# A change to a kernel

A Trainium2 kernel in Tile for eight cores. Each change is traced through the code before it is run; then its result is given, and at the end why.

## The inputs

From the reference program:

~~~python
kernel_name = 'mk_audio_tower_d1_tok_audfeat768_r4_4eade9'
~~~

The reference program's inputs, by name, type and shape, before any split over the cores:

~~~text
x: bfloat16 [128, 125, 192]
L0_tok_gamma: bfloat16 [192]
L0_tok_beta: bfloat16 [192]
L0_tok_w: bfloat16 [192]
L0_tok_b: bfloat16 [1]
L0_attn_w_qkv: bfloat16 [192, 2304]
L0_attn_w_out: bfloat16 [768, 192]
L0_attn_b_out: bfloat16 [192]
L0_ffn_shared_gate: bfloat16 [192, 384]
L0_ffn_shared_up: bfloat16 [192, 384]
L0_ffn_shared_down: bfloat16 [384, 192]
L0_ffn_routed_gate: bfloat16 [3, 192, 384]
L0_ffn_routed_up: bfloat16 [3, 192, 384]
L0_ffn_routed_down: bfloat16 [3, 384, 192]
L0_ffn_router_w: bfloat16 [192, 3]
L0_ffn_routing_bias: bfloat16 [3]
~~~

## The kernel

This version passes the check below.

~~~python
import numpy as np
import ml_dtypes
from contextlib import ExitStack
import concourse.bass as bass
import concourse.tile as tile
from concourse import mybir
BF = mybir.dt.bfloat16
F32 = mybir.dt.float32
I32 = mybir.dt.int32
ACT = mybir.ActivationFunctionType
ALU = mybir.AluOpType
AX = mybir.AxisListType
ET = mybir.EngineType
NB, NT, KP, D = 16, 125, 87, 192
H, DH, E, I = 12, 64, 3, 384
HP = H // 2
INNER = H * DH
BS = [4, 4, 4, 4]
NG = len(BS)
OB = [sum(BS[:g]) for g in range(NG)]
MB = max(BS)
PM = 116
def gt(g):
    return BS[g] * KP
def nch(g):
    return -(-gt(g) // PM)
def cn(g):
    return -(-gt(g) // nch(g))
def c0(g, c):
    return min(c * cn(g), gt(g) - cn(g))
EPS = 1e-5
BIG = 1e26
TAB = "exp_and_others"
TAB0 = "natural_log_exp_and_others"
def input_shard_spec():
    return {"x": (("core_a", "core_b", "hbm"), None, None)}
def kernel(tc, ins, outs):
    nc = tc.nc
    out = outs[0]
    x = ins["x"]
    ident_np = np.eye(128, dtype=np.float32).astype(ml_dtypes.bfloat16)
    iota_np = np.broadcast_to(np.arange(KP, dtype=np.float32), (128, KP)).astype(ml_dtypes.bfloat16)
    cb_np = np.concatenate([ident_np, iota_np], axis=1)
    tri_np = np.where(np.arange(NT)[None, :] < np.arange(128)[:, None], -1e-30, 0.0).astype(np.float32)
    cb_d = nc.inline_tensor(np.ascontiguousarray(cb_np), name="cbf")
    tri_d = nc.inline_tensor(tri_np, name="ctri")
    with ExitStack() as es:
        cp = es.enter_context(tc.sbuf_pool(name="const", bufs=1))
        wk = es.enter_context(tc.sbuf_pool(name="work", bufs=2))
        pp = es.enter_context(tc.psum_pool(name="ps", bufs=8))
        es.enter_context(tc.manual_schedule(engines={ET.PE, ET.Activation, ET.DVE, ET.Pool}))
        TT = nc.vector.tensor_tensor
        STT = nc.vector.scalar_tensor_tensor
        TS = nc.vector.tensor_scalar
        MM = nc.tensor.matmul
        def ps(dtype=F32):
            return pp.tile([128, 512 if dtype == F32 else 1024], dtype, name="bank", tag="bank")
        dma = nc.sync.dma_start
        cb = cp.tile([128, 128 + KP], BF, name="cb")
        tri = cp.tile([128, NT], F32, name="tri")
        x_sb = cp.tile([128, NB, D], BF, name="x_sb")
        gb = cp.tile([128, 3, D], BF, name="gb")
        b0 = cp.tile([128, 1], BF, name="b0")
        xv = x[:, :, :].rearrange("b n d -> n b d")
        def load_x(g):
            dma(out=x_sb[:NT, OB[g]:OB[g] + BS[g], :], in_=xv[:, OB[g]:OB[g] + BS[g], :])
        load_x(0)
        dma(out=gb[:, 0, :], in_=ins["L0_tok_gamma"][:].partition_broadcast(128))
        dma(out=gb[:, 1, :], in_=ins["L0_tok_w"][:].partition_broadcast(128))
        dma(out=cb[:, :], in_=cb_d[:, :])
        dma(out=tri[:, :], in_=tri_d[:, :])
        dma(out=gb[:, 2, :], in_=ins["L0_tok_beta"][:].partition_broadcast(128))
        dma(out=b0[:, :], in_=ins["L0_tok_b"][:].partition_broadcast(128))
        load_x(1)
        wqkv = cp.tile([128, 2, 3 * INNER], BF, name="wqkv")
        dma(out=wqkv[:, 0, :], in_=ins["L0_attn_w_qkv"][0:128, :])
        dma(out=wqkv[64:128, 1, :], in_=ins["L0_attn_w_qkv"][128:192, :])
        load_x(2)
        load_x(3)
        ident = cb[:, 0:128]
        iota = cb[:, 128:128 + KP]
        dma(out=x_sb[NT:NT + 1, :, :], in_=ins["L0_attn_b_out"][:].partition_broadcast(NB).unsqueeze(0))
        wo = cp.tile([128, HP, D], BF, name="wo")
        dma(out=wo[:, :, :], in_=ins["L0_attn_w_out"][:, :].rearrange("(a p) d -> p a d", p=128))
        rw = cp.tile([128, 3, E], BF, name="rw")
        rwd = ins["L0_ffn_router_w"]
        dma(out=rw[:, 0, :], in_=rwd[0:128, :])
        dma(out=rw[0:64, 1, :], in_=rwd[128:192, :])
        dma(out=rw[64:128, 1, :], in_=rwd[0:64, :])
        dma(out=rw[:, 2, :], in_=rwd[64:192, :])
        rb = cp.tile([128, E], BF, name="rb")
        dma(out=rb[:, :], in_=ins["L0_ffn_routing_bias"][:].partition_broadcast(128))
        wgu = cp.tile([128, 2, 2, 4, I], BF, name="wgu")
        for j, nm in enumerate(("gate", "up")):
            s = ins["L0_ffn_shared_" + nm]
            r = ins["L0_ffn_routed_" + nm]
            dma(out=wgu[:, 0, j, 0, :], in_=s[0:128, :])
            dma(out=wgu[0:64, 1, j, 0, :], in_=s[128:192, :])
            dma(out=wgu[:, 0, j, 1:4, :], in_=r[:, 0:128, :].rearrange("e k i -> k e i"))
            dma(out=wgu[0:64, 1, j, 1:4, :], in_=r[:, 128:192, :].rearrange("e k i -> k e i"))
        wd = cp.tile([128, 4, 3, D], BF, name="wd")
        dma(out=wd[:, 0, :, :], in_=ins["L0_ffn_shared_down"][:, :].rearrange("(a p) d -> p a d", p=128))
        dma(out=wd[:, 1:4, :, :].rearrange("p e a d -> p (e a) d"),
            in_=ins["L0_ffn_routed_down"][:, :, :].rearrange("e (a p) d -> p (e a) d", p=128))
        ones = cp.tile([128, 1], BF, name="ones")
        P = cp.tile([128, NB, 2 * PM + KP], BF, name="P")
        V1 = [cp.tile([128, MB, H, DH + 1], BF, name=f"V{i}") for i in range(2)]
        zz = cp.tile([128, NB, H], F32, name="zz")
        am = cp.tile([128, 4], F32, name="am")
        fl = cp.tile([128, 1], F32, name="fl")
        epst = cp.tile([128, 1], F32, name="epst")
        nc.gpsimd.memset(epst[:, :], EPS)
        mhalf = cp.tile([128, MB], F32, name="mhalf")
        nmr = cp.tile([128, NB], F32, name="nmr")
        nc.gpsimd.memset(mhalf[:, :], -0.5)
        nc.gpsimd.memset(P[96:128, 0:BS[0], PM:PM + KP], 1.0)
        nc.vector.memset(wqkv[0:64, 1, :], 0.0)
        nc.vector.memset(V1[0][:, :, :, DH:], 1.0)
        nc.vector.memset(P[:, :, 0:PM], 0.0)
        nc.gpsimd.memset(P[96:128, OB[1]:OB[2], PM:PM + KP], 1.0)
        nc.gpsimd.memset(V1[1][:, :, :, DH:], 1.0)
        nc.gpsimd.memset(ones[:, :], 1.0)
        nc.gpsimd.memset(fl[:, :], 0.0)
        nc.gpsimd.memset(P[:, 0:OB[1], PM + KP:], 0.0)
        nc.gpsimd.memset(P[96:128, OB[2]:, PM:PM + KP], 1.0)
        def fills():
            nc.gpsimd.memset(P[:, OB[1]:, PM + KP:], 0.0)
            nc.gpsimd.memset(wgu[64:128, 1, :, :, :].bitcast(F32), 0.0)
        nc.scalar.preload_act_table_set(TAB0)
        gw = cp.tile([128, D], F32, name="gw")
        junk = cp.tile([128, 2, D], F32, name="junk")
        gsum = cp.tile([128, 1], F32, name="gsum")
        bsum = cp.tile([128, 1], F32, name="bsum")
        csum = cp.tile([128, 1], F32, name="csum")
        xn = cp.tile([128, NB, D], BF, name="xn")
        rank = cp.tile([128, NB], F32, name="rank")
        sc = cp.tile([128, NB], F32, name="sc")
        rstd = cp.tile([128, NB], F32, name="rstd")
        mv = cp.tile([128, NB, 2], F32, name="mv")
        G = [dict() for _ in range(NG)]
        MC = max(nch(g) for g in range(NG))
        def rsqrt(o, var, tmp):
            nc.gpsimd.tensor_scalar(out=tmp, in0=var, scalar1=EPS, scalar2=None, op0=ALU.add)
            nc.gpsimd.tensor_tensor(out=o, in0=tmp, in1=mhalf[:o.shape[0], 0:o.shape[1]], op=ALU.pow)
        ticks = [0]
        due = {}
        def defer(d, f):
            due.setdefault(ticks[0] + d, []).append(f)
        def run(fs):
            for f in fs:
                ticks[0] += 1
                for q in due.pop(ticks[0], []):
                    q()
                f()
        def chain(fs, first=1, per=1):
            for i, f in enumerate(fs):
                defer(first + i // per, f)
        def flush():
            while due:
                ticks[0] += 1
                for q in due.pop(ticks[0], []):
                    q()
        def sel_a(g, per=1):
            bs = range(OB[g], OB[g] + BS[g])
            gs = slice(OB[g], OB[g] + BS[g])
            nb = BS[g]
            n = NT
            dot = wk.tile([128, MB], F32, name="dot")
            st = wk.tile([128, MB, 6], F32, name="st")
            t = wk.tile([128, 6, MB], F32, name="tsm")
            ib = wk.tile([128, MB], I32, name="ib")
            s3 = wk.tile([128, 3, MB], BF, name="s3")
            G[g]["s3"] = s3
            mean, var = mv[:n, gs, 0], mv[:n, gs, 1]
            y, y2, a, u, r, v = (t[:n, i, 0:nb] for i in range(6))
            def bn(i):
                nc.vector.bn_stats(out=st[:n, i, :], in_=x_sb[:n, bs[i], :])
            def ag(i):
                nc.vector.bn_aggr(out=mv[:n, bs[i], :], in_=st[:n, i, :])
            def dt(i):
                STT(out=junk[:n, i % 2], in0=x_sb[:n, bs[i], :], scalar=1.0, in1=gw[:n], op0=ALU.mult, op1=ALU.mult,
                    accum_out=dot[:n, i:i + 1])
            def acts():
                nc.scalar.activation(out=v, in_=var, func=ACT.Ln, bias=epst[:n, 0:1])
                nc.scalar.activation(out=y, in_=v, func=ACT.Exp, scale=-0.5)
            def sq():
                TT(out=y2, in0=y, in1=y, op=ALU.mult)
            def vy():
                STT(out=a, in0=var, scalar=EPS, in1=y2, op0=ALU.add, op1=ALU.mult)
            def wf():
                TS(out=a, in0=a, scalar1=-0.5, scalar2=1.5, op0=ALU.mult, op1=ALU.add)
            def yw():
                TT(out=y, in0=y, in1=a, op=ALU.mult)
            def shift():
                TS(out=ib[:n, 0:nb], in0=v.bitcast(I32), scalar1=1, scalar2=None, op0=ALU.arith_shift_right)
            def magic():
                TS(out=y.bitcast(I32), in0=ib[:n, 0:nb], scalar1=-1, scalar2=0x5f375a86, op0=ALU.mult, op1=ALU.add)
            def ve():
                TS(out=v, in0=var, scalar1=EPS, scalar2=None, op0=ALU.add)
            def cen():
                STT(out=u, in0=mean, scalar=gsum[:n, 0:1], in1=dot[:n, 0:nb], op0=ALU.mult, op1=ALU.add)
            def uy():
                TT(out=u, in0=u, in1=y, op=ALU.mult)
            def fin():
                TT(out=r, in0=u, in1=a, op=ALU.mult)
            def rs():
                TT(out=rstd[:n, gs], in0=y, in1=a, op=ALU.mult)
            def nm():
                STT(out=nmr[:n, gs], in0=mean, scalar=-1.0, in1=rstd[:n, gs], op0=ALU.mult, op1=ALU.mult)
            def sc1():
                TS(out=s3[:n, 0, 0:nb], in0=r, scalar1=csum[:n, 0:1], scalar2=None, op0=ALU.add)
                TS(out=sc[:n, gs], in0=r, scalar1=csum[:n, 0:1], scalar2=None, op0=ALU.add)
            def sc2():
                TT(out=s3[:n, 1, 0:nb], in0=sc[:n, gs], in1=s3[:n, 0, 0:nb], op=ALU.subtract)
                TT(out=v, in0=sc[:n, gs], in1=s3[:n, 0, 0:nb], op=ALU.subtract)
            def sc3():
                TT(out=s3[:n, 2, 0:nb], in0=v, in1=s3[:n, 1, 0:nb], op=ALU.subtract)
            def norm():
                for b in bs:
                    if g == 0:
                        nc.scalar.activation(out=xn[:n, b, :], in_=x_sb[:n, b, :], func=ACT.Identity,
                                             scale=rstd[:n, b:b + 1], bias=nmr[:n, b:b + 1])
                    else:
                        nc.gpsimd.tensor_scalar(out=xn[:n, b, :], in0=x_sb[:n, b, :], scalar1=rstd[:n, b:b + 1],
                                                scalar2=nmr[:n, b:b + 1], op0=ALU.mult, op1=ALU.add)
            def weights():
                STT(out=gw[:], in0=gb[:, 0, :], scalar=1.0, in1=gb[:, 1, :], op0=ALU.mult, op1=ALU.mult, accum_out=gsum[:])
            def bias():
                STT(out=junk[:, 0], in0=gb[:, 2, :], scalar=1.0, in1=gb[:, 1, :], op0=ALU.mult, op1=ALU.mult,
                    accum_out=bsum[:])
                TS(out=gsum[:], in0=gsum[:], scalar1=-1.0, scalar2=None, op0=ALU.mult)
            def both(*f):
                return lambda: [q() for q in f]
            B = lambda i: (lambda: bn(i))
            A = lambda i: (lambda: ag(i))
            T = lambda i: (lambda: dt(i))
            stats = [B(0)] + [both(B(i), A(i - 1)) for i in range(1, nb)]
            if g == 0:
                fs = stats + [weights, A(nb - 1), acts, bias, T(0), lambda: TT(out=csum[:], in0=bsum[:], in1=b0[:], op=ALU.add),
                              T(1), sq, T(2), vy, *([T(3)] if nb > 3 else []), wf, cen, rs, uy, nm, fin, norm, sc1, sc2, sc3]
                for f in fs:
                    f()
                return
            fs = stats + [both(A(nb - 1), T(0)), T(1)]
            if g == 1:
                fs += [both(acts, lambda: nc.scalar.preload_act_table_set(TAB))] + [T(i) for i in range(2, nb)]
            else:
                fs += [both(ve, T(2))] + [T(i) for i in range(3, nb)] + [shift, magic, sq, vy, wf, yw, cen, sq, vy, wf, yw]
            fs += [both(sq, cen), vy, both(wf, uy), both(rs, fin), nm, both(sc1, norm), sc2, sc3]
            chain(fs, per=per)
        def sel_b(g):
            bs = range(OB[g], OB[g] + BS[g])
            n = NT
            s3 = G[g]["s3"]
            sr = [ps() for _ in range(-(-BS[g] // 4))]
            row = lambda i: sr[i // 4][:n, (i % 4) * n:(i % 4 + 1) * n]
            for i, b in enumerate(bs):
                for k in range(3):
                    MM(row(i), lhsT=s3[:n, k, i:i + 1].to_broadcast([n, n]), rhs=ident[:n, :n], start=(k == 0), stop=(k == 2))
            jk = wk.tile([128, 2, NT], BF, name="jk")
            def rk(b, i):
                STT(out=jk[:n, i % 2], in0=row(i), scalar=sc[:n, b:b + 1], in1=tri[:n],
                    op0=ALU.subtract, op1=ALU.is_gt, accum_out=rank[:n, b:b + 1])
            def oh(b):
                TS(out=P[:n, b, PM:PM + KP], in0=iota[:n], scalar1=rank[:n, b:b + 1], scalar2=None, op0=ALU.is_equal)
            for i, b in enumerate(bs):
                rk(b, i)
                if i > 0:
                    oh(b - 1)
            oh(bs[-1])
        def sel_c(g):
            n = NT
            T = gt(g)
            G[g]["xnT"] = xnT = wk.tile([128, 2, MB * KP], BF, name="xnT")
            for k in range(2):
                gx = ps()
                for i in range(BS[g]):
                    b = OB[g] + i
                    MM(gx[:, i * KP:(i + 1) * KP], lhsT=xn[:n, b, k * 64:k * 64 + 128], rhs=P[:n, b, PM:PM + KP],
                       start=True, stop=True)
                if k == 0 or g > 0:
                    nc.scalar.copy(out=xnT[:, k, 0:T], in_=gx[:, 0:T])
                else:
                    nc.vector.tensor_copy(out=xnT[:, k, 0:T], in_=gx[:, 0:T])
        def alloc_qkv(g):
            G[g]["qT"] = wk.tile([128, HP, MB * KP], BF, name="qT")
            G[g]["kT"] = wk.tile([128, HP, MB * KP], BF, name="kT")
            G[g]["oT"] = wk.tile([128, HP, MB * KP], BF, name="oT")
        def qk_unit(g, p):
            xnT = G[g]["xnT"]
            T = gt(g)
            for j in range(2):
                t = ps()
                e0 = j * INNER + p * 128
                for k in range(2):
                    MM(t[:, 0:T], lhsT=wqkv[:, k, e0:e0 + 128], rhs=xnT[:, k, 0:T], start=(k == 0), stop=(k == 1))
                if j == 0:
                    nc.scalar.copy(out=G[g]["qT"][:, p, 0:T], in_=t[:, 0:T])
                else:
                    (nc.scalar.copy if p % 2 else nc.vector.tensor_copy)(out=G[g]["kT"][:, p, 0:T], in_=t[:, 0:T])
        def v_unit(g, b):
            xnT = G[g]["xnT"]
            bs = slice(b * KP, (b + 1) * KP)
            for j in range(2):
                t = ps()
                e0 = 2 * INNER + j * 384
                for k in range(2):
                    MM(t[:KP, 0:384], lhsT=xnT[:, k, bs], rhs=wqkv[:, k, e0:e0 + 384], start=(k == 0), stop=(k == 1))
                nc.scalar.copy(out=V1[g % 2][:KP, b, j * 6:(j + 1) * 6, 0:DH],
                               in_=t[:KP, 0:384].rearrange("p (h d) -> p h d", h=6))
        def qkv_units(g):
            alloc_qkv(g)
            return [lambda p=p: qk_unit(g, p) for p in range(HP)] + [lambda b=b: v_unit(g, b) for b in range(BS[g])]
        def at_r(g, u, mx=False):
            qT, kT = G[g]["qT"], G[g]["kT"]
            b, hf = divmod(u, 2)
            bs = slice(b * KP, (b + 1) * KP)
            w = 3 * KP
            def scores(T, a, bb, start):
                for j in range(3):
                    for par in range(2):
                        r = slice(par * 64, par * 64 + 64)
                        MM(T[par][:KP, j * KP:(j + 1) * KP], lhsT=a[r, hf * 3 + j, bs], rhs=bb[r, hf * 3 + j, bs],
                           start=start, stop=True, skip_group_check=not start)
            if mx:
                S = [ps(), ps()]
                scores(S, qT, kT, True)
                nm = wk.tile([128, 2, 3], BF, name="nm", bufs=1)
                for par in range(2):
                    nc.vector.tensor_reduce(out=nm[:KP, par], in_=S[par][:KP, 0:w].rearrange("p (j m) -> p j m", j=3),
                                            axis=AX.X, op=ALU.max, negate=True)
            T = [ps(), ps()]
            if mx:
                for par in range(2):
                    for j in range(3):
                        MM(T[par][:KP, j * KP:(j + 1) * KP], lhsT=nm[:KP, par, j:j + 1].to_broadcast([KP, KP]),
                           rhs=ident[:KP, :KP], start=(j == 0), stop=False, skip_group_check=True)
            scores(T, kT, qT, not mx)
            at = wk.tile([128, 2, w], BF, name="at", bufs=4)
            for par in range(2):
                nc.scalar.activation(out=at[:KP, par, :], in_=T[par][:KP, 0:w], func=ACT.Exp, scale=DH ** -0.5)
            G[g]["at", u] = at
        def at_c(g, u):
            at = G[g]["at", u]
            b, hf = divmod(u, 2)
            O = ps()
            for j in range(3):
                for par in range(2):
                    i = 2 * j + par
                    MM(O[:KP, i * (DH + 1):(i + 1) * (DH + 1)], lhsT=at[:KP, par, j * KP:(j + 1) * KP],
                       rhs=V1[g % 2][:KP, b, hf * 6 + i, :], start=True, stop=True)
            if hf == 0:
                G[g]["o", b] = wk.tile([128, H, DH], BF, name="o", bufs=3)
            Ov = O[:KP, 0:6 * (DH + 1)].rearrange("p (h d) -> p h d", h=6)
            hs = slice(hf * 6, hf * 6 + 6)
            z = zz[:KP, OB[g] + b, hs]
            nc.vector.reciprocal(out=z, in_=Ov[:, :, DH])
            ob = G[g]["o", b]
            defer(1, lambda: TT(out=ob[:KP, hs, :], in0=Ov[:, :, 0:DH], in1=z.unsqueeze(2).to_broadcast([KP, 6, DH]), op=ALU.mult))
        def at_x(g, b):
            o = G[g]["o", b]
            tp = ps(BF)
            for p in range(HP):
                nc.tensor.transpose(tp[:, p * 88:p * 88 + KP], in_=o[:KP, 2 * p:2 * p + 2, :].rearrange("p h d -> p (h d)"),
                                    identity=ident[:KP, :KP])
            nc.scalar.copy(out=G[g]["oT"][:, :, b * KP:(b + 1) * KP], in_=tp[:, 0:HP * 88].rearrange("p (a n) -> p a n", a=HP)[:, :, 0:KP])
        def alloc_ffn(g):
            G[g]["h"] = wk.tile([128, MC, D], F32, name="h")
            G[g]["hn"] = wk.tile([128, MC, 2 * D], BF, name="hn")
            G[g]["hnT"] = wk.tile([128, 3, MB * KP], BF, name="hnT")
            G[g]["lp"] = None
        def wout(g, c):
            n = cn(g)
            hp = ps()
            hs = hp[:n, 0:D]
            t0 = c0(g, c)
            bl = list(range(t0 // KP, (t0 + n - 1) // KP + 1))
            for i, b in enumerate(bl):
                o = PM + t0 - b * KP
                MM(hs, lhsT=P[:NT + 1, OB[g] + b, o:o + n], rhs=x_sb[:NT + 1, OB[g] + b, :], start=(i == 0), stop=False)
            for p in range(HP):
                MM(hs, lhsT=G[g]["oT"][:, p, t0:t0 + n], rhs=wo[:, p, :], start=False, stop=(p == HP - 1))
            st = wk.tile([128, 6], F32, name="st2")
            nc.vector.bn_stats(out=st[:n, :], in_=hs)
            nc.scalar.copy(out=G[g]["h"][:n, c, :], in_=hs)
            m2 = wk.tile([128, 4], F32, name="m2", bufs=3)
            def stat():
                nc.vector.bn_aggr(out=m2[:n, 0:2], in_=st[:n, :])
                rsqrt(m2[:n, 2:3], m2[:n, 1:2], m2[:n, 3:4])
            G[g]["m2", c] = m2
            chain([stat, lambda: None, lambda: None, lambda: ln_a(g, c), lambda: ln_b(g, c)])
        def ln_a(g, c):
            n = cn(g)
            h, m2 = G[g]["h"], G[g]["m2", c]
            hf = wk.tile([128, D], F32, name="hf", bufs=3)
            for o in (hf[:n, :], G[g]["hn"][:n, c, 0:D]):
                TS(out=o, in0=h[:n, c, :], scalar1=m2[:n, 0:1], scalar2=m2[:n, 2:3], op0=ALU.subtract, op1=ALU.mult)
            G[g]["hf", c] = hf
        def ln_b(g, c):
            n = cn(g)
            hn, hf = G[g]["hn"], G[g]["hf", c]
            nc.gpsimd.tensor_tensor(out=hn[:n, c, D:], in0=hf[:n], in1=hn[:n, c, 0:D], op=ALU.subtract)
        def tr(g, c):
            n = cn(g)
            hn, hnT = G[g]["hn"], G[g]["hnT"]
            tp = ps(BF)
            for k in range(3):
                nc.tensor.transpose(tp[:, k * PM:k * PM + n], in_=hn[:n, c, k * 128:(k + 1) * 128], identity=ident[:n, :n])
            nc.scalar.copy(out=hnT[:, :, c0(g, c):c0(g, c) + n], in_=tp[:, 0:3 * PM].rearrange("p (k n) -> p k n", k=3)[:, :, 0:n])
        def router(g):
            n = cn(g)
            NCH = nch(g)
            hnT = G[g]["hnT"]
            lp = ps()
            for c in range(NCH):
                for k in range(3):
                    MM(lp[:n, c * E:(c + 1) * E], lhsT=hnT[:, k, c0(g, c):c0(g, c) + n], rhs=rw[:, k, :],
                       start=(k == 0), stop=(k == 2))
            r = wk.tile([128, 4, MC, E], F32, name="r")[:, :, 0:NCH, :]
            m = wk.tile([128, 2, MC, 1], F32, name="m")[:, :, 0:NCH, :]
            TT(out=r[:n, 0], in0=lp[:n, 0:NCH * E].rearrange("p (c e) -> p c e", c=NCH),
               in1=rb[:n].unsqueeze(1).to_broadcast([n, NCH, E]), op=ALU.add)
            nc.scalar.activation(out=r[:n, 1], in_=r[:n, 0], func=ACT.Exp, scale=-1.0)
            G[g]["cw"] = cw = wk.tile([128, MC, E], F32, name="cw")[:, 0:NCH, :]
            kp = r[:n, 2]
            chain([
                lambda: TS(out=r[:n, 1], in0=r[:n, 1], scalar1=1.0, scalar2=None, op0=ALU.add),
                lambda: nc.vector.reciprocal(out=r[:n, 0], in_=r[:n, 1]),
                lambda: nc.vector.tensor_reduce(out=m[:n, 0], in_=r[:n, 0], axis=AX.X, op=ALU.min),
                lambda: TT(out=r[:n, 1], in0=r[:n, 0], in1=m[:n, 0].to_broadcast([n, NCH, E]), op=ALU.not_equal),
                lambda: TT(out=m[:n, 1], in0=r[:n, 1, :, 1:2], in1=r[:n, 1, :, 2:3], op=ALU.mult),
                lambda: (TS(out=kp[:, :, 0:1], in0=m[:n, 1], scalar1=-1.0, scalar2=1.0, op0=ALU.mult, op1=ALU.add),
                         STT(out=kp[:, :, 1:2], in0=m[:n, 1], scalar=1.0, in1=r[:n, 1, :, 2:3], op0=ALU.add, op1=ALU.subtract),
                         nc.vector.tensor_copy(out=kp[:, :, 2:3], in_=r[:n, 1, :, 2:3])),
                lambda: TT(out=r[:n, 1], in0=kp, in1=r[:n, 0], op=ALU.mult),
                lambda: nc.vector.tensor_reduce(out=m[:n, 0], in_=r[:n, 1], axis=AX.X, op=ALU.add),
                lambda: nc.vector.reciprocal(out=m[:n, 1], in_=m[:n, 0]),
                lambda: TS(out=r[:n, 3], in0=r[:n, 1], scalar1=0.5, scalar2=None, op0=ALU.mult),
                lambda: TT(out=cw[:n], in0=r[:n, 3], in1=m[:n, 1].to_broadcast([n, NCH, E]), op=ALU.mult)])
        def gu_units(g):
            G[g]["hT"] = hT = wk.tile([128, 4, 3, MB * KP], BF, name="hT")
            T = gt(g)
            hnT = G[g]["hnT"]
            def unit(e, it):
                q = []
                for j in range(2):
                    q.append(ps())
                    for k in range(2):
                        MM(q[j][:, 0:T], lhsT=wgu[:, k, j, e, it * 128:(it + 1) * 128], rhs=hnT[:, k, 0:T],
                           start=(k == 0), stop=(k == 1))
                th = wk.tile([128, MB * KP], F32, name="th", bufs=3)
                sg = wk.tile([128, MB * KP], BF, name="sg", bufs=3)
                nc.scalar.activation(out=th[:, 0:T], in_=q[0][:, 0:T], func=ACT.Tanh, scale=0.5)
                pool = (0, 2, 1)[it] if e == 3 else (0, 2, 2)[it]
                if pool:
                    us = wk.tile([128, MB * KP], BF, name="us", bufs=3)
                    nc.scalar.copy(out=us[:, 0:T], in_=q[1][:, 0:T])
                def fin():
                    if pool == 2:
                        nc.gpsimd.tensor_tensor(out=hT[:, e, it, 0:T], in0=us[:, 0:T], in1=sg[:, 0:T], op=ALU.mult)
                    elif pool:
                        TT(out=hT[:, e, it, 0:T], in0=us[:, 0:T], in1=sg[:, 0:T], op=ALU.mult)
                    else:
                        TT(out=hT[:, e, it, 0:T], in0=q[1][:, 0:T], in1=sg[:, 0:T], op=ALU.mult)
                defer(1, lambda: STT(out=sg[:, 0:T], in0=th[:, 0:T], scalar=1.0, in1=q[0][:, 0:T], op0=ALU.add, op1=ALU.mult))
                defer(2, fin)
            return [lambda e=e, it=it: unit(e, it) for e in range(4) for it in range(3)]
        def dn_units(g, last=False):
            hT, h, cw = G[g]["hT"], G[g]["h"], G[g]["cw"]
            n = cn(g)
            y = wk.tile([128, MC, D + 2], BF, name="y")
            def unit(c):
                dn = [ps(), ps()]
                for e in range(4):
                    for it in range(3):
                        MM(dn[e // 2][:n, (e % 2) * D:(e % 2 + 1) * D], lhsT=hT[:, e, it, c0(g, c):c0(g, c) + n],
                           rhs=wd[:, e, it, :], start=(it == 0), stop=(it == 2))
                a = wk.tile([128, D], F32, name="a", bufs=4)
                def acc(e):
                    STT(out=(y[:n, c, 0:D] if e == 3 else a[:n]), in0=dn[e // 2][:n, (e % 2) * D:(e % 2 + 1) * D],
                        scalar=(cw[:n, c, e - 1:e] if e else 0.5), in1=(a[:n] if e else h[:n, c, :]),
                        op0=ALU.mult, op1=ALU.add)
                acc(0)
                if last:
                    for e in range(1, 4):
                        acc(e)
                else:
                    for e in range(1, 4):
                        defer(e, lambda e=e: acc(e))
            us = [lambda c=c: unit(c) for c in range(nch(g))]
            if last:
                return send3(g, y, us)
            return us + [lambda: defer(4, lambda: send(g, y))]
        def flag(y):
            zf = zz[:KP].rearrange("p b h -> p (b h)")
            nc.vector.tensor_reduce(out=am[:KP, 0:1], in_=zf, axis=AX.X, op=ALU.max)
            nc.vector.tensor_reduce(out=am[:KP, 1:2], in_=zf, axis=AX.X, op=ALU.min)
            TS(out=am[:KP, 2:3], in0=am[:KP, 0:1], scalar1=BIG, scalar2=None, op0=ALU.is_lt)
            TS(out=am[:KP, 3:4], in0=am[:KP, 1:2], scalar1=1.0 / BIG, scalar2=None, op0=ALU.is_gt)
            TT(out=am[:KP, 2:3], in0=am[:KP, 2:3], in1=am[:KP, 3:4], op=ALU.mult)
            TS(out=fl[:KP], in0=am[:KP, 2:3], scalar1=-1.0, scalar2=1.0, op0=ALU.mult, op1=ALU.add)
            nc.vector.tensor_copy(out=y[:PM, 0, D:], in_=fl[:PM].to_broadcast([PM, 2]))
        ov = out[:, :, :].rearrange("b k d -> (b k) d").rearrange("(r t) d -> t r d", r=8)
        def store(g, c, ev):
            s = c * cn(g) - c0(g, c)
            t0 = OB[g] * KP + c0(g, c)
            dma(out=ov[t0 + s:t0 + cn(g)], in_=ev[s:cn(g), :, 0:D])
        def send(g, y):
            ev = [wk.tile([128, 8, D + 2], BF, name=f"ev{c}") for c in range(nch(g))]
            es2 = ExitStack()
            cc = es2.enter_context(tc.collective(replica_groups=[list(range(8))],
                                                 shared_outs=[e[:cn(g), :, 0:D] for e in ev], sems=1))
            (recv,) = cc.sems
            inc = 0
            for c in range(nch(g)):
                inc += cc.remote_dma_broadcast_einops(ev[c][:cn(g), :, 0:D], y[:cn(g), c, 0:D], remote_sem=recv,
                                                      repeat="R p f -> S p R f")
            def rest():
                cc.wait_inc(recv, inc, acquire=[e[:cn(g), :, 0:D] for e in ev])
                es2.close()
                for c in range(nch(g)):
                    store(g, c, ev[c])
            defer(8, rest)
        def send3(g, y, us):
            ev = G[g]["ev"] = [wk.tile([128, 8, D + 2], BF, name=f"ev{c}") for c in range(nch(g))]
            es2 = ExitStack()
            w = [D + 2] + [D] * nch(g)
            cc = []
            def first():
                flag(y)
                cc.append(es2.enter_context(tc.collective(replica_groups=[list(range(8))],
                                                          shared_outs=[ev[c][:cn(g), :, 0:w[c]] for c in range(nch(g))], sems=nch(g))))
            def one(c):
                us[c]()
                cc[0].remote_dma_broadcast_einops(ev[c][:cn(g), :, 0:w[c]], y[:cn(g), c, 0:w[c]], remote_sem=cc[0].sems[c],
                                                  repeat="R p f -> S p R f")
            def last():
                for c in range(nch(g)):
                    cc[0].wait_inc(cc[0].sems[c], 16, acquire=[ev[c][:cn(g), :, 0:w[c]]])
                    store(g, c, ev[c])
                es2.close()
            return [first] + [lambda c=c: one(c) for c in range(nch(g))] + [last]
        def tail_steps(g, mx=False):
            alloc_ffn(g)
            R = lambda u: at_r(g, u, mx)
            C = lambda u: at_c(g, u)
            X = lambda b: at_x(g, b)
            W = lambda c: wout(g, c)
            Tr = lambda c: tr(g, c)
            nu = 2 * BS[g]
            nk = nch(g)
            need = lambda c: (c0(g, c) + cn(g) - 1) // KP
            seq = [[(R, 0), (R, 1)]]
            done = -1
            wd_ = 0
            for u in range(nu):
                st = [(C, u)]
                if u + 2 < nu:
                    st.append((R, u + 2))
                if u >= 3 and u % 2 == 1:
                    st.insert(0, (X, u // 2 - 1))
                    done = u // 2 - 1
                elif wd_ < nk and need(wd_) <= done:
                    st.insert(0, (W, wd_))
                    wd_ += 1
                seq.append(st)
            seq.append([])
            seq.append([(X, BS[g] - 1)])
            td = 0
            for c in range(wd_):
                if td < wd_ - 1:
                    pass
            while wd_ < nk:
                seq.append([(Tr, td)] if td < wd_ - 1 else [])
                td += bool(seq[-1])
                seq.append([(W, wd_)])
                wd_ += 1
            while td < nk:
                left = nk - td
                seq += ([[], [], []] if left == 1 else [[]]) + [[(Tr, td)]]
                td += 1
            seq.append([(lambda _: router(g), 0)])
            def step(st):
                for f, a in st:
                    f(a)
            return [lambda st=st: step(st) for st in seq]
        def merge(a, b):
            na, nb = len(a), len(b)
            j = 0
            r = []
            for i, f in enumerate(a):
                r.append(f)
                while j < nb and (j + 1) * na <= (i + 1) * nb:
                    r.append(b[j])
                    j += 1
            return r + b[j:]
        sel_a(0)
        sel_b(0)
        sel_c(0)
        q0 = qkv_units(0)
        run([lambda: sel_a(1, 2)] + q0[:7] + [lambda: None, lambda: sel_b(1)] + q0[7:] + [lambda: sel_c(1), fills])
        for g in range(NG):
            pre = [lambda: sel_a(g + 2, 2 if g == 0 else 1)] if g + 2 < NG else []
            mid = [lambda: sel_b(g + 2)] if g + 2 < NG else []
            post = [lambda: sel_c(g + 2)] if g + 2 < NG else []
            gu = gu_units(g - 1) if g > 0 else []
            dn = dn_units(g - 1) if g > 0 else []
            qk = qkv_units(g + 1) if g + 1 < NG else [lambda: None] * 4
            fill = pre + gu + qk[:3] + dn + qk[3:8] + mid + qk[8:] + post
            run(merge(tail_steps(g), fill))
        run(gu_units(NG - 1) + [lambda: None] * 2)
        run(dn_units(NG - 1, True))
        flush()
        bp = ps()
        MM(bp[:1, 0:8], lhsT=ones[:cn(NG - 1), 0:1], rhs=G[NG - 1]["ev"][0][:cn(NG - 1), :, D:D + 1].rearrange("p r o -> p (r o)"),
           start=True, stop=True)
        bad = cp.tile([1, 1], mybir.dt.int32, name="bad")
        nbf = cp.tile([1, 1], F32, name="nbf")
        nc.vector.tensor_reduce(out=nbf[:], in_=bp[:1, 0:8], axis=AX.X, op=ALU.add)
        nc.vector.tensor_copy(out=bad[:], in_=nbf[:])
        nbad = nc.values_load(bad[:1, :1], min_val=0, max_val=8 * 128)
        with tc.If(nbad > 0):
            for g in range(NG):
                sel_c(g)
                for stage in (qkv_units, lambda g: merge(tail_steps(g, True), [lambda: None] * 40), gu_units, dn_units):
                    run(stage(g))
                    flush()
~~~

## The check

Each version is built for the chip and then run in the instruction-level simulator with its race detector on. The run must end, and the outputs must be finite and agree with the reference within bounds. A version can fail by a data race, a semaphore race, a deadlock, NaN or inf, wrong values, a read of memory that it has not written, or a refusal by the build. The simulator fills memory that was never written with NaN and refuses most reads of bytes that still belong to an earlier tile. Tile gives a tile its slot at its first write; tiles of one tag take their slots in the order in which the code first writes them, while other ready work may be reordered; a deadlock over slots is found when the kernel is built. The race detector takes semaphore waits and drains, with what follows from them, as order. Queue order serves between TensorE's matmuls and transposes, except in the row-tile case below; on another engine it does not order a compute instruction's write after an earlier compute instruction's read, whatever the distance. It also counts as data races, when nothing orders them, two engines on one PSUM bank and 32-partition quadrant, reads included; two matmuls from different row tiles of one tiling mode into one bank and quadrant; and two Pool instructions in which different Q7 cores both read or both write the same 16 partitions, the cores being counted from each operand's start partition. A wait on an engine's compute instruction covers its earlier compute instructions. Most reads of SBUF or PSUM bytes last written under another tensor's name are refused, padding included.

## Change 1, to the kernel above

~~~diff
--- before.py
+++ after.py
@@ -15,7 +15,7 @@
 H, DH, E, I = 12, 64, 3, 384
 HP = H // 2
 INNER = H * DH
-BS = [4, 4, 4, 4]
+BS = [3, 5, 5, 3]
 NG = len(BS)
 OB = [sum(BS[:g]) for g in range(NG)]
 MB = max(BS)
~~~

### Trace

1. The diff has one hunk: `BS = [4, 4, 4, 4]` becomes `[3, 5, 5, 3]`. It alters OB to [0, 3, 8, 13], MB to 5, `gt` to 261/435/435/261, `nch` to 3/4/4/3, `cn` to 87/109/109/87 and MC to 4. It touches every wk tile sized by MB or MC, a new tag `ev3`, the second bank in `sel_b`, and the lengths of the lists that `run` and `chain` pace by ticks.

2. Do the matmul outputs stay within a bank? `gx`, `t` and `q[j]` use T = 435 fp32 columns, 1740 bytes, inside 2 KiB. In `sel_b`, `sr` gets ceil(5/4) = 2 banks; row 3 ends at column 500, and row 4 starts the second bank. Router uses 4*3 = 12 columns. The 512-column limit holds.

3. Chunks: for T = 435, `c0` gives 0, 109, 218, 326. In `wout` the last chunk has t0 = 326, with b = 3 giving o = 116+326-261 = 181, ending at 290, and b = 4 giving o = 94, ending at 203; P is 319 wide. In `store`, s = 327-326 = 1, so the rows written are 327 to 434 and no output row is written twice. `min(c * cn(g), gt(g) - cn(g))` keeps the access inside.

4. Space: the constants are about 68.6 KB (P 10208, wgu 12288, V1 12480, wqkv 9216, x_sb and xn 6144 each, and others). The old work tiles are about 103 KB. Growth: q/k/o 6264, xnT 696, hnT 1044, hT 4176, th/sg/us 2088, h 1536, hn 1536, y 776, ev3 6208, V1 3120, about 27.4 KB. The sum is near 199 KB, against the roughly 208 KiB usable that the Trainium skill's page on SBUF gives. The margin exceeds 5 KiB, so space does not refuse the kernel.

5. Group 0 with nb = 3: `*([T(3)] if nb > 3 else [])` drops the fourth dot, `stats` covers blocks 0 to 2, `A(nb - 1)` is A(2), and `cen` reads dot[0:3], all written. `sel_a(0)` calls its functions immediately, so `sel_b(0)` follows `sc3`.

6. Group 1 goes through `chain(fs, per=per)` with per = 2. Does the chain finish before its consumer? At nb = 5, `stats` has 5 entries, then `both(A(nb - 1), T(0))` and `T(1)` make 7, acts with preload 8, T(2) to T(4) make 11. The tail `both(sq, cen)`, vy, `both(wf, uy)`, `both(rs, fin)`, nm, `both(sc1, norm)`, sc2, sc3 makes 19. Indices run from 0 to 18.

7. `run` increments the tick first, so `sel_a(1, 2)` executes at tick 1 and entry i falls due at tick 1 + 1 + i//2. Entry 0 is at tick 2, entry 9 at tick 6, sc1 (16) and sc2 (17) at tick 10, sc3 (18) at tick 11.

8. The list is `[lambda: sel_a(1, 2)] + q0[:7] + [lambda: None, lambda: sel_b(1)]`. `q0` now has 6+3 = 9 units, but the slice still takes 7: ticks 2 to 8. The None is tick 9 and `sel_b(1)` tick 10. With four blocks the chain had 17 entries and sc3, index 16, came at tick 10, just ahead, since due entries run before `f()`. With five it comes one tick late.

9. Who then writes `s3[:n, 2, 0:nb]` of group 1 before `sel_b(1)`? Its matmuls read `lhsT=s3[:n, k, i:i + 1]` for k = 0, 1, 2. sc1 writes row 0, sc2 row 1, and only `sc3` writes row 2. It is traced later, so dependency tracking sees a read followed by a write and cannot order the write first. Tag `s3` has two slots; group 0 used one, and group 1's second slot has no earlier contents under this name. Bytes of row 2 are read unwritten on every schedule.

10. Consequence: unwritten bytes hold NaN in the simulator, and the matmul would carry it into `row(i)`, the rank and the one-hot selection. The read of unwritten bytes precedes that spread.

11. Remaining place: the final flag matmul uses `ones[:87]` and `ev[0][:87]`; `flag` writes the 116 rows of y from `fl`, memset to 0. That access is covered.

12. Weighing: shapes, banks and space hold. The certain fault is the read of `s3` row 2 by `sel_b(1)` before `sc3`, met early in the run. The forecast is a failure as a read of never-written memory, with NaN as the nearest alternative label.

Verdict before the run: it reads memory that it has not written, or goes out of bounds (chance of passing: 4 in 100).

### Result

The version read memory that it had not written, or went out of bounds.

~~~text
concourse.bass_interp.WorkerFailure: Worker process crashed during simulation: 1 (exit code 1), 2 (exit code 1), 3 (exit code 1), 4 (exit code 1), 5 (exit code 1), 6 (exit code 1), 7 (exit code 1), 8 (exit code 1)
Worker 1 raised RuntimeError: Attempt to read data for sbuf tensor s3_249 (id: 49) accessed memory that's uninitialized
(The other workers' errors are in this exception's `raised`, and on stderr.)
~~~

## Trying a fix

Steps 8 and 9 found this fault: the message's uninitialized `s3_249`, reported by worker 1, is group 1's `s3`, read at tick 10 before `sc3` at tick 11. Moving `sel_b(1)` one unit later supplies the missing tick and keeps the new group sizes.

~~~diff
--- before.py
+++ after.py
@@ -599,5 +599,5 @@
         sel_c(0)
         q0 = qkv_units(0)
-        run([lambda: sel_a(1, 2)] + q0[:7] + [lambda: None, lambda: sel_b(1)] + q0[7:] + [lambda: sel_c(1), fills])
+        run([lambda: sel_a(1, 2)] + q0[:8] + [lambda: None, lambda: sel_b(1)] + q0[8:] + [lambda: sel_c(1), fills])
         for g in range(NG):
             pre = [lambda: sel_a(g + 2, 2 if g == 0 else 1)] if g + 2 < NG else []
~~~

`sel_b(1)` moves to tick 11, where `run` first executes the due `sc3`, so all three rows are written. Group 2's chain ends at tick 18 of its run, before `sel_b(2)` at 25; group 3 has over 25 ticks. The transposes keep at least five ticks after their `wout`. No tile grows. Remaining risks are the 109-row and 87-row broadcasts and a bank deadlock, both unlikely because the earlier version built. Chance of passing: 88 in 100.

The patched version passed the check.

The patch cures the fault: `sc3` and `sel_b(1)` share tick 11, and due entries run before `f()`. The run passed with `BS = [3, 5, 5, 3]` intact; the patched version was not run on a chip. It gives up only the old place in the issue order, since one more V unit of group 0 now comes ahead of `sel_b(1)`. A second `lambda: None` before `sel_b(1)` would supply the same tick.

## Why change 1 failed

Tile takes dependencies from the order in which the code issues the accesses. A read issued before the write is ordered before it, so no wait can help. The same lines stood in the first kernel, where four blocks protected them: the chain had 17 entries and its last fell due at tick 10, just ahead of `sel_b(1)`.

A chip would be harmed too: the third term of the score sum would be whatever the bytes held, which can corrupt ranks (not run).

The trace in hindsight. The forecast was right. Steps 7 to 9 decided it. Recounted, the entries are 19 for five blocks and 17 for four, the growth terms that step 4 lists add up to 27444 bytes (small tiles such as `tsm` and `r` add a few hundred more), and the last chunk's offsets are 181 to 290 and 94 to 203. The patched version keeps both five-block groups and passed, so it supports steps 2, 3 and 4 on banks, chunks and space. The trace named no second fault, and the run showed none.

To carry over. When a size sets the length of a deferred chain but its consumer sits at a hard-coded place in the list, recount the tick of the last write that the consumer needs against the tick at which it reads.
